# A change to a kernel

A Trainium2 kernel in raw Bass. Each change is traced through the code before it is run; then its result is given, and at the end why.

## The kernel

This version passes the check below. Parts that the changes do not touch are left out, as marked.

~~~python
from contextlib import ExitStack
import concourse.bass as bass
from concourse import mybir
ALU = mybir.AluOpType
ACT = mybir.ActivationFunctionType
AX = mybir.AxisListType
F32 = mybir.dt.float32
F32R = mybir.dt.float32r
BF16 = mybir.dt.bfloat16
I32 = mybir.dt.int32
U8 = mybir.dt.uint8
P = 128
# ... lines 13 to 15 left out
LEAK = 0.01
def since(eng, sem, count):
    if isinstance(count, int) and count <= 0:
        return
    eng.wait_ge(sem, count)
def quads(eng, n, body):
    for s in range(4):
        body(0, s)
    with eng.Fori(1, n // 4 - 1) as i:
        for s in range(4):
            body(i, s)
    for s in range(4):
        body(n // 4 - 1, s)
# ... lines 29 to 33 left out
def moe_attention(nc, x, cond, fside, mask, wt, wg, w_gate, w_up, w_down, sw_gate, sw_up, sw_down,
                  g_in, null_bias, wq, wkv, wo, g_out, out):
    NB, S, H = x.shape
    E, _, M = w_gate.shape
    G = cond.shape[1]
    SM = sw_gate.shape[1]
    KC = H // P
    MC = M // P
    NT = NB * S
# ... lines 43 to 48 stand in the diff
    ys_dram = nc.dram_tensor("ys_dram", (NSLOT * P, H), F32, kind="Internal").ap()
    base = (nc.sbuf_base + 31) // 32 * 32
    end = nc.sbuf_usable_end
    ctx = ExitStack()
# ... lines 53 to 56 left out
    def sb(where, name, shape, dt):
        size = {F32: 4, F32R: 4, I32: 4, BF16: 2, U8: 1}[dt]
        for d in shape[1:]:
            size *= d
        t = nc.alloc_sbuf_tensor_at(name, shape, dt, offset=cursor[where][1])
        cursor[where][1] += (size + 31) // 32 * 32
        assert cursor[where][1] <= end, (name, cursor[where][1] - end)
        return t
    EXPERT_BYTES = E * (KC * 2 * M + MC * H) * 4
    WORK_BYTES, ROUTE_BYTES = 44 * 1024, 14 * 1024 + 512
    SHARED_BYTES = 2 * (KC * 2 * SM + SM // P * H) * 4
# ... lines 68 to 75 left out
    region("attn_b", cursor["work"][0])
    region("attn_c", cursor["route"][0])
    wgu = sb("experts", "wgu", [P, E, KC, 2 * M], F32)
    wdn = sb("experts", "wdn", [P, E, MC, H], F32)
    raw = [sb("stage", f"raw{j}", [P, KC, SM], F32) for j in range(3)]
    sh_w = [[sb("shared", f"sw{j}{half}", [P, KC, SM], F32R) for half in "hl"] for j in range(3)]
    xb = sb("work", "xb", [P, 4, H], F32)
    xT0 = sb("work", "xT0", [P, 2, KC, P], F32)
    region("prep", cursor["work"][1])
    xTh = sb("work", "xTh", [P, 2, KC, P], F32R)
    xTl = sb("work", "xTl", [P, 2, KC, P], F32R)
    act_h = sb("work", "act_h", [P, 2, SM], F32)
    hTh = sb("work", "hTh", [P, KC, P], F32R)
    hTl = sb("work", "hTl", [P, KC, P], F32R)
    prep_end = cursor["work"][1]
# ... lines 91 to 96 stand in the diff
    ones_f = sb("route", "ones_f", [NB, P], F32)
    tok = sb("tiny", "tok", [P, NB], F32)
    rank8 = sb("route", "rank8", [P, E], F32)
# ... lines 100 to 102 left out
    wt_row = sb("route", "wt_row", [E, H], F32)
    wg_row = sb("route", "wg_row", [E, G], F32)
    cond_row = sb("route", "cond_row", [NB, G], F32)
    wtT = sb("route", "wtT", [P, KC, E], F32)
    wgT = sb("route", "wgT", [G, E], F32)
    condT = sb("route", "condT", [G, NB], F32)
    glog = sb("route", "glog", [NB, E], F32)
    gdiag = sb("route", "gdiag", [NB, NB, E], F32)
    r = {k: sb("route", "r_" + k, [P, NB, E], F32) for k in ("logit", "oh1", "oh2", "a", "b")}
    picks = sb("route", "picks", [P, NB, E], BF16)
    c = {k: sb("tiny", "c_" + k, [P, NB], F32) for k in ("max1", "max2", "t", "sum", "w1", "w2", "p")}
# ... lines 114 to 116 left out
    pos = sb("tiny", "pos", [P, NB, 2], I32)
    e_of_slot = sb("tiny", "e_of_slot", [P, 4 + NSLOT], I32)
    cur_pos = sb("tiny", "cur_pos", [P, 4, 2], I32)
    cur_tok = sb("tiny", "cur_tok", [P, 4, 1], F32)
    id_row = sb("tiny", "id_row", [NSLOT, P], F32)
    idx = sb("tiny", "idx", [P, NSLOT], I32)
    cur_idx = sb("tiny", "cur_idx", [P, 4, 1], I32)
    yb = mixb
    NH = null_bias.shape[0]
    D = G
# ... lines 127 to 173 left out
    spare = sb("tiny", "spare", [1, 6], F32)
    cur_y = sb("tiny", "cur_y", [P, 4, 2], I32)
    assert cursor["attn_c"][1] <= cursor["tiny"][0] and cursor["prep"][1] <= prep_end
    x1_dram = nc.dram_tensor("x1_dram", (NT, H), F32, kind="Internal").ap()
    ps = [ctx.enter_context(nc.psum_tensor(f"bank{j}", [P, 512], F32)) for j in range(8)]
    T_, H_, L_, D_ = ps[0], ps[1], ps[2], ps[3]
    GB, UB = ps[4:6], ps[6:8]
    names = {}
    def sem(name):
        names[name] = ctx.enter_context(nc.semaphore(name))
        return names[name]
    consts = sem("consts_written")
    small_in = sem("small_inputs_in")
    raw_in = [sem(f"shared_raw_in{j}") for j in range(3)]
    sh_hi, sh_lo = sem("shared_high_split"), sem("shared_low_split")
# ... lines 189 to 201 stand in the diff
    sg, lk, hd = sem("gate_scaled"), sem("leaky_done"), sem("hidden_done")
# ... lines 203 to 209 stand in the diff
    eht, ehc, edn, eyc = sem("e_h_turned"), sem("e_hT_copied"), sem("e_down_done"), sem("e_y_copied")
    ys_out = [sem(f"ys_stored{s}") for s in range(2)]
    N_FILLS, N_CONST = 5, 11
# ... lines 213 to 238 left out
    ORDER = (("x", "v", "k", "q0", "q1", "p0"), ("x", "v", "q2", "q3", "p0"))
    def event(i, s, what):
# ... lines 241 to 243 left out
        done = [(t, w) for t in range(4) for w in ORDER[t % 2] if 4 * i + t + ahead.get(w, 2) < NB]
# ... lines 245 to 247 left out
    def wait_apart(eng, sem, count, word):
        eng.wait_ge(sem, count)
        eng.memset(spare[:, word:word + 1], 0.0)
    N_ASMALL = 7
    def attention_sync(sp):
# ... lines 253 to 255 left out
        sp.dma_start(gout[:], g_out.rearrange("(a h) -> a h", a=1).to_broadcast([P, H])).then_inc(wo_in, 16)
        def load_mix(i, s):
# ... lines 258 to 262 left out
            sp.dma_start(x1[:, par, :], mix_dram[bass.ts(b, P), :]).then_inc(z_in[par], 16)
        def store_x1(i, s):
# ... lines 265 to 268 left out
            sp.dma_start(x1_dram[bass.ts(b, P), :], x1[:, par, :]).then_inc(x1_out[par], 16)
        def load_resid(i, s):
# ... lines 271 to 273 left out
            sp.dma_start(resid[:, par, :], x1_dram[bass.ts(b, P), :]).then_inc(rb_in[par], 16)
        def store_out(i, s):
# ... lines 276 to 279 left out
            sp.dma_start(out[bass.ds(b, 1)].rearrange("a s h -> (a s) h"), ob[:, par, :]).then_inc(o_out[par], 16)
# ... lines 281 to 299 left out
    def attention_gpsimd(pl):
        pl.wait_ge(bias_in, 16)
        pl.affine_select(out=bias[:], in_=bias[:], compare_op=ALU.is_ge, fill=NEG, base=0,
                         pattern=[[0, NH], [-1, P]], channel_multiplier=1).then_inc(a_const, 1)
        pl.memset(half_neg[:], -0.5).then_inc(a_const, 1)
        pl.memset(eps[:], EPS).then_inc(a_const, 1)
        pl.tensor_copy(ident_b[:], ident[:]).then_inc(a_const, 1)
# ... lines 307 to 312 left out
        pl.drain()
# ... lines 314 to 317 left out
        def gather(i, s):
# ... lines 319 to 328 left out
            if not (isinstance(i, int) and i == 0):
                pl.tensor_copy(cur_y[:, s, :], pos[:, bass.ds(b, 1), :].rearrange("p a b -> p (a b)"))
                pl.drain()
            for k, y in enumerate((y1, y2)):
                pl.indirect_dma_start(y[:, par, :], None, ys_dram,
                                      bass.IndirectOffsetOnAxis(ap=cur_y[:, s, k:k + 1], axis=0)).then_inc(y_in[par], 16)
        def scale_in(i, s):
# ... lines 336 to 339 left out
            pl.tensor_tensor(ln["ve"][:], ln["mv"][:, 1:2], eps[:], ALU.add).then_inc(ln_ve, 1)
            pl.wait_ge(ln_ve, b + 1)
            pl.tensor_tensor(ln["rs"][:], ln["ve"][:], half_neg[:], ALU.pow).then_inc(ln_rs, 1)
        def normal(i, s, hf):
# ... lines 344 to 346 left out
            pl.tensor_tensor(prob[:, hs, :], prob[:, hs, :],
                             a16["rs"][:, hs].unsqueeze(2).to_broadcast([P, NH // 2, P]), ALU.mult).then_inc(norm_ok, 1)
        def finish(i, s):
# ... lines 350 to 353 left out
            pl.tensor_tensor(fl["ve"][:], fl["mv"][:, 1:2], eps[:], ALU.add).then_inc(f_ve, 1)
# ... lines 355 to 357 left out
            pl.tensor_tensor(ob[:, par, :], ob[:, par, :], gout[:], ALU.mult).then_inc(f_g, 1)
            pl.wait_ge(f_g, b + 1)
            pl.wait_ge(rb_in[par], 8 * (b - par) + 16)
            pl.tensor_tensor(ob[:, par, :], ob[:, par, :], resid[:, par, :], ALU.add).then_inc(f_o, 1)
# ... lines 362 to 378 left out
    def wq_high(act, k):
        if k == 0:
            act.wait_ge(dd, NB)
        act.wait_ge(g8_ok, 1)
        act.wait_ge(wq_in[k % 2], 16 * (k // 2 + 1))
        act.activation(wqh[:, k, :], wq_raw[:, k % 2, :], ACT.Copy, scale=gin8[:, k:k + 1]).then_inc(wq_hi, 1)
# ... lines 385 to 388 left out
        act.activation(wkh[:, k, 3 * D:KW], wnull[:, k, :], ACT.Copy).then_inc(wk_hi, 1)
    def wq_low(dve, k):
        if k == 0:
            dve.wait_ge(a_small, 16 * N_ASMALL)
            dve.wait_ge(dd, NB)
            dve.tensor_scalar(gin8[:], gin[:], float(D) ** -0.5, None, ALU.mult).then_inc(g8_ok, 1)
# ... lines 395 to 397 left out
            dve.tensor_scalar(mneg[0:NB, :], mask_in[:].bitcast(U8), -1.0, -NEG, ALU.add, ALU.mult).then_inc(g8_ok, 1)
# ... lines 399 to 404 left out
        dve.scalar_tensor_tensor(null_tmp[:].rearrange("p (h d) -> p h d", d=D),
                                 wq_raw[:, k % 2, :].rearrange("p (h d) -> p h d", d=D), gin8[:, k:k + 1],
                                 nkb[:].unsqueeze(1).to_broadcast([P, NH, D]), ALU.mult, ALU.mult).then_inc(null_s, 1)
        dve.wait_ge(null_s, 2 * k + 1)
        dve.tensor_reduce(wnull[:, k, :], null_tmp[:].rearrange("p (h d) -> p h d", d=D), AX.X, ALU.add).then_inc(null_s, 1)
        dve.wait_ge(wq_hi, k + 1)
        dve.scalar_tensor_tensor(wql[:, k, :], wq_raw[:, k % 2, :], gin8[:, k:k + 1], wqh[:, k, :].bitcast(F32),
                                 ALU.mult, ALU.subtract).then_inc(wq_lo, 1)
# ... lines 413 to 419 left out
        dve.tensor_tensor(wkl[:, k, 3 * D:KW], wnull[:, k, :], wkh[:, k, 3 * D:KW].bitcast(F32),
                          ALU.subtract).then_inc(wk_lo, 1)
    SB = ps[0:4]
    OB = ps[4:6]
# ... lines 424 to 428 left out
    def evacuate(eng, kind):
        mine, done = (pj_hi, pj) if kind == "h" else (pj_lo, pj_hi)
        def bank(m, par):
            eng.wait_ge(done, m + 1)
            return AB[par]
        def x(i, s, m, par):
# ... lines 435 to 437 left out
            halves(eng, kind, xnh[:, q, :, cols], xnl[:, q, :, cols], src).then_inc(mine, 1)
# ... lines 439 to 456 left out
        def p0(i, s, m, par):
            halves(eng, kind, p0Th[:], p0Tl[:], bank(m, par)[:, 0:P]).then_inc(mine, 1)
        return x, v, k, q, p0
    def attention_scalar(act):
# ... lines 461 to 463 left out
        def exps(i, s, hf):
# ... lines 465 to 470 left out
            act.activation(a16["p0"][:, hs], a16["shift"][:, hs], ACT.Exp).then_inc(exp_d, 1)
        def pv(i, s):
# ... lines 473 to 475 left out
            for m in range(2):
# ... lines 477 to 480 left out
                act.activation(oTh[:, cs, :], OB[m][:].rearrange("p (c n) -> p c n", c=QC // 2), ACT.Copy).then_inc(pv_hi, 1)
        def turned(i, s):
            b = 4 * i + s
            for n in range(4):
                act.wait_ge(pt_d, 4 * b + n + 1)
                since(act, pv_d, 2 * b)
                act.activation(pTh[:, 4 * n:4 * n + 4, :], SB[n][:].rearrange("p (h n) -> p h n", h=4), ACT.Copy).then_inc(pt_hi, 1)
        def split_wo(n):
# ... lines 489 to 492 left out
            act.activation(woh[:, cs, :], wo_raw[:, cs, :], ACT.Copy).then_inc(wo_hi, 1)
        first(x, v, k, q, split_wo)
        act.wait_ge(nvw_done, 1)
        act.activation(woxh[0:NH, :], SB[0][0:NH, :], ACT.Copy).then_inc(wox_hi, 1)
# ... lines 497 to 533 left out
    def attention_vector(dve):
        dve.wait_ge(edn, NSLOT)
        x, v, k, q, p0 = evacuate(dve, "l")
        def norm_in(i, s):
# ... lines 538 to 542 left out
            dve.scalar_tensor_tensor(x1[:, par, :], y1[:, par, :], c["w1"][:, bass.ds(b, 1)], x1[:, par, :],
                                     ALU.mult, ALU.add).then_inc(ln_s, 1)
            dve.wait_ge(ln_s, 4 * b + 1)
            dve.scalar_tensor_tensor(x1[:, par, :], y2[:, par, :], c["w2"][:, bass.ds(b, 1)], x1[:, par, :],
                                     ALU.mult, ALU.add).then_inc(ln_s, 1)
# ... lines 548 to 551 left out
        def norm_apply(i, s):
# ... lines 553 to 556 left out
            dve.tensor_scalar(y1[:, par, :], x1[:, par, :], ln["mv"][:, 0:1], ln["rs"][:, 0:1],
                              ALU.subtract, ALU.mult).then_inc(xn_ok, 1)
        def scores(i, s, hf):
# ... lines 560 to 570 left out
            dve.scalar_tensor_tensor(a16["negm"][:, hs], a16["max"][:, hs], -1.0, nln[:, s, hs],
                                     ALU.mult, ALU.min).then_inc(neg_ok, 1)
            dve.wait_ge(neg_ok, 2 * b + hf + 1)
            dve.tensor_tensor(a16["shift"][:, hs], a16["negm"][:, hs], nln[:, s, hs], ALU.subtract).then_inc(shift_ok, 1)
        def sums(i, s, hf):
# ... lines 576 to 578 left out
            dve.tensor_tensor(a16["tot"][:, hs], a16["sum"][:, hs], a16["p0"][:, hs], ALU.add).then_inc(tot_ok, 1)
# ... lines 580 to 582 left out
            dve.tensor_tensor(p0pad[:, hs], a16["p0"][:, hs], a16["rs"][:, hs], ALU.mult).then_inc(p0_ok, 1)
# ... lines 584 to 600 left out
        def out_norm(i, s):
# ... lines 602 to 606 left out
            dve.tensor_scalar(ob[:, par, :], OB[0][:], fl["mv"][:, 0:1], fl["rs"][:, 0:1],
                              ALU.subtract, ALU.mult).then_inc(f_n, 1)
# ... lines 609 to 617 left out
        def between(n):
            if n < 4:
                (norm_apply if n % 2 else norm_in)(0, 2 + n // 2)
            if n >= 3:
                dve.wait_ge(wo_hi, n - 2)
                cs = slice(2 * (n - 3), 2 * (n - 2))
                dve.tensor_tensor(wol[:, cs, :], wo_raw[:, cs, :], woh[:, cs, :].bitcast(F32),
                                  ALU.subtract).then_inc(wo_lo, 1)
        first(x, v, k, q, between)
        dve.wait_ge(wox_hi, 1)
        dve.tensor_tensor(woxl[0:NH, :], SB[0][0:NH, :], woxh[0:NH, :].bitcast(F32), ALU.subtract).then_inc(wox_lo, 1)
# ... lines 629 to 650 left out
    def attention_tensor(pe):
# ... lines 652 to 654 left out
        def x(i, s, m, par):
# ... lines 656 to 658 left out
            for kk in range(KC):
                mm = pe.transpose(dst[:, kk * P:(kk + 1) * P], y1[:, j, kk * P:(kk + 1) * P], ident[:])
            mm.then_inc(pj, 1)
        def v(i, s, m, par):
            q_, cols = (s // 2) % 2, slice((s % 2) * P, (s % 2 + 1) * P)
            dst = bank(m, par)
            pe.wait_ge(pj_lo, m - 1 if isinstance(m, int) and m < FIRST else m)
            for kk in range(KC):
                mm = split3(pe, dst[:, 0:D + NH], (xnh[:, q_, kk, cols], xnl[:, q_, kk, cols]),
                            (wkh[:, kk, 2 * D:KW], wkl[:, kk, 2 * D:KW]), kk == 0, kk == KC - 1)
            mm.then_inc(pj, 1)
        def columns(dst, w, q_):
            for kk in range(KC):
                mm = split3(pe, dst, (w[0][:, kk, :], w[1][:, kk, :]), (xnh[:, q_, kk, :], xnl[:, q_, kk, :]),
# ... lines 673 to 677 left out
        def q(i, s, m, par, cc):
            dst = bank(m, par)
            for j in range(2):
                cols = slice((2 * cc + j) * P, (2 * cc + j + 1) * P)
                mm = columns(dst[:, j * 2 * P:(j + 1) * 2 * P], (wqh[:, :, cols], wql[:, :, cols]), (s // 2) % 2)
            mm.then_inc(pj, 1)
        def scores(i, s):
# ... lines 685 to 692 left out
            for n in range(4):
# ... lines 694 to 696 left out
                for cc in (2 * n, 2 * n + 1):
                    mm = split3(pe, SB[n][:, (cc % 2) * 2 * P:(cc % 2 + 1) * 2 * P],
# ... lines 699 to 701 left out
                mm.then_inc(sim_d, 1)
        def turn_probs(i, s):
            b = 4 * i + s
            for n in range(4):
                if n % 2 == 0:
                    pe.wait_ge(norm_ok, 2 * b + n // 2 + 1)
                for h in range(4 * n, 4 * n + 4):
                    mm = pe.transpose(SB[n][:, (h % 4) * P:(h % 4 + 1) * P], prob[:, h, :], ident[:])
                mm.then_inc(pt_d, 1)
# ... lines 711 to 713 left out
            pe.transpose(dst[:, 0:P], p0pad[:], ident[:]).then_inc(pj, 1)
        def pv(i, s):
# ... lines 716 to 718 left out
            for m in range(2):
# ... lines 720 to 723 left out
                for j in range(2):
                    hs = slice(8 * m + j, 8 * m + 8, 2)
                    mm = split3(pe, OB[m][:], (vzh[:, s, 2 * j:2 * j + 2, :].rearrange("p a d -> p (a d)"),
                                               vzl[:, s, 2 * j:2 * j + 2, :].rearrange("p a d -> p (a d)")),
                                (pTh[:, hs, :], pTl[:, hs, :]), j == 0, j == 1)
                mm.then_inc(pv_d, 1)
# ... lines 730 to 747 left out
        for cc in range(QC):
            mm = pe.matmul(SB[0][0:NH, :], nvsel[:, cc * NH:(cc + 1) * NH], wo_raw[:, cc, :],
                           start=(cc == 0), stop=(cc == QC - 1))
        mm.then_inc(nvw_done, 1)
# ... lines 752 to 755 left out
            projections(i, s, "vkq", v=v, k=k, q=q)
            out_projection(*at(i, s, -1))
            turn_probs(i, s)
# ... lines 759 to 764 stand in the diff
        pl.memset(below[:], 1.0).then_inc(consts, 1)
        pl.memset(ones_b[:], 1.0).then_inc(consts, 1)
        pl.memset(ones_f[:], 1.0).then_inc(consts, 1)
        pl.memset(zeros[:], 0.0).then_inc(consts, 1)
        pl.wait_ge(consts, N_FILLS)
        pl.affine_select(out=ident[:], in_=ident[:], compare_op=ALU.not_equal, fill=1.0, base=0,
                         pattern=[[-1, P]], channel_multiplier=1).then_inc(consts, 1)
        pl.affine_select(out=below[:], in_=below[:], compare_op=ALU.is_gt, fill=0.0, base=0,
                         pattern=[[1, P]], channel_multiplier=-1).then_inc(consts, 1)
        exact = dict(allow_small_or_imprecise_dtypes=True)
        pl.iota(tok[:], pattern=[[P, NB]], base=0, channel_multiplier=1, **exact).then_inc(consts, 1)
        pl.iota(rank8[:], pattern=[[-1, E]], base=E, channel_multiplier=0, **exact).then_inc(consts, 1)
        pl.iota(steps128[:], pattern=[[P, MAXT - 1]], base=P, channel_multiplier=0, **exact).then_inc(consts, 1)
        pl.iota(slots[:], pattern=[[1, NSLOT]], base=0, channel_multiplier=0, **exact).then_inc(consts, 1)
# ... lines 779 to 789 stand in the diff
        quads(pl, NB, scatter)
# ... lines 791 to 801 stand in the diff
        attention_gpsimd(pl)
    @block.sync
    def _(sp):
# ... lines 805 to 830 stand in the diff
        with nc.allow_non_contiguous_dma(reason="columns of a few hundred elements"):
            sp.dma_start(gin[:], g_in.rearrange("(k p) -> p k", p=P)).then_inc(a_small, 16)
            for j in range(2):
# ... lines 834 to 840 left out
        def store_y(i, s):
            n = 4 * i + s
            sp.wait_ge(eyc, n + 1)
            sp.dma_start(ys_dram[bass.ts(n, P), :], yb[:, s % 2, :]).then_inc(ys_out[s % 2], 16)
        for s in range(4):
            store_y(0, s)
        for k in range(KC):
            with sp.Fori(1 + 4 * k, 5 + 4 * k) as i:
# ... lines 849 to 858 left out
            sp.wait_ge(ys_out[s], 16 * (NSLOT // 2))
        attention_sync(sp)
    @block.scalar
# ... lines 862 to 907 stand in the diff
            since(act, egu, n - 1)
            act.activation(xT0[:, par], T_[:].rearrange("p (k n) -> p k n", k=KC), ACT.Copy).then_inc(exc, 1)
        def step2(i, s):
            n, par = 4 * i + s, s % 2
            if not (isinstance(i, int) and n == NSLOT - 1):
# ... lines 913 to 915 left out
            act.activation(eact[:, par, :], GB[par][:, 0:M], ACT.Copy, scale=LEAK).then_inc(esg, 1)
            ycopy(n - 1, 1 - par)
        def ycopy(n, par):
            if isinstance(n, int) and n < 0:
                return
            since(act, edn, n + 1)
            if isinstance(n, int) and n < 2:
# ... lines 923 to 925 left out
            act.activation(yb[:, par, :], UB[par][:], ACT.Copy).then_inc(eyc, 1)
# ... lines 927 to 929 left out
        for k in range(KC):
            with act.Fori(1 + 4 * k, 5 + 4 * k) as i:
# ... lines 932 to 938 left out
    @block.vector
    def _(dve):
        dve.wait_ge(prep_t, 1)
# ... lines 942 to 958 stand in the diff
            count[0] += 1
            dve.wait_ge(route_v, count[0])
        def over_e(v):
            return v.unsqueeze(2).to_broadcast([P, NB, E])
        def over_t(v):
            return v.unsqueeze(1).to_broadcast([P, NB, E])
        logit, oh1, oh2, ta, tb = (r[k][:] for k in ("logit", "oh1", "oh2", "a", "b"))
        dve.wait_ge(consts, N_CONST)
        dve.wait_ge(prep_t, 2)
        link(dve.tensor_copy(glog[:], ps[1][0:NB, 0:E]))
        dve.tensor_tensor(gdiag[:], ident[0:NB, 0:NB].unsqueeze(2).to_broadcast([NB, NB, E]),
# ... lines 970 to 989 stand in the diff
            dve.tensor_tensor(xTl[:, par], T_[:].rearrange("p (k n) -> p k n", k=KC), xTh[:, par].bitcast(F32),
                              ALU.subtract).then_inc(xlo, 1)
        def hlow(n):
            if isinstance(n, int) and n < 0:
                return
            since(dve, hhi, n + 1)
            dve.tensor_tensor(hTl[:], H_[:].rearrange("p (k n) -> p k n", k=KC), hTh[:].bitcast(F32),
                              ALU.subtract).then_inc(hlo, 1)
        def leaky(n, par):
            since(dve, sg, n + 1)
            dve.tensor_tensor(act_h[:, par, :], act_h[:, par, :], GB[par][:], ALU.max).then_inc(lk, 1)
        def hidden(n, par):
            since(dve, ud, n + 1)
            since(dve, lk, n + 1)
            dve.tensor_tensor(act_h[:, par, :], act_h[:, par, :], UB[par][:], ALU.mult).then_inc(hd, 1)
        def mix(n, par, slot):
            if isinstance(n, int) and n < 0:
                return
            since(dve, dd, n + 1)
# ... lines 1009 to 1015 stand in the diff
            leaky(n, par)
# ... lines 1017 to 1023 stand in the diff
            link(dve.tensor_tensor(c["w2"][:], c["t"][:], c["sum"][:], ALU.mult))
            link(dve.scalar_tensor_tensor(c["p"][:], c["sum"][:], TINY, c["w2"][:], ALU.add, ALU.add))
# ... lines 1026 to 1031 stand in the diff
            zero_col = small["z"][:, 0:1].to_broadcast([P, NB])
            for e in range(E):
                step = dve.tensor_tensor_scan(tb[:, :, e], ta[:, :, e], zero_col, 0.0, ALU.add, ALU.add)
            link(step)
            link(dve.tensor_copy(small["n"][:], tb[:, NB - 1, :]))
            link(dve.tensor_tensor(many[:], small["n"][:].unsqueeze(2).to_broadcast([P, E, MAXT - 1]),
                                   steps128[:].unsqueeze(1).to_broadcast([P, E, MAXT - 1]), ALU.is_gt))
            link(dve.tensor_reduce(small["tiles"][:], many[:], AX.X, ALU.add))
            link(dve.tensor_scalar(small["tiles"][:], small["tiles"][:], 1.0, None, ALU.add))
# ... lines 1041 to 1046 stand in the diff
            for k, oh in enumerate((oh1, oh2)):
                link(dve.tensor_tensor(ta, tb, oh, ALU.mult))
                link(dve.tensor_reduce(c["t"][:], ta, AX.X, ALU.add))
                step = dve.tensor_copy(pos[:, :, k], c["t"][:])
                if k:
                    step.then_inc(pos_ok, 1)
                else:
                    link(step)
            link(dve.tensor_tensor(per_slot[:], slots[:].unsqueeze(2).to_broadcast([P, NSLOT, E - 1]),
                                   small["ends"][:, 0:E - 1].unsqueeze(1).to_broadcast([P, NSLOT, E - 1]), ALU.is_ge))
            link(dve.tensor_reduce(many_flat, per_slot[:], AX.X, ALU.add))
            dve.tensor_copy(e_of_slot[:, 4:], many_flat).then_inc(route_v, 1)
# ... lines 1059 to 1077 stand in the diff
        def ehcopy(n, par):
            if isinstance(n, int) and n < 0:
                return
            since(dve, eht, n + 1)
            since(dve, edn, n - 1)
            dve.tensor_copy(ehT[:, par], H_[:, 0:M].rearrange("p (k n) -> p k n", k=MC)).then_inc(ehc, 1)
        def step2(i, s):
# ... lines 1085 to 1087 left out
            dve.tensor_tensor(eact[:, par, :], eact[:, par, :], GB[par][:, 0:M], ALU.max).then_inc(elk, 1)
            since(dve, elk, n + 1)
            dve.tensor_tensor(eact[:, par, :], eact[:, par, :], GB[par][:, M:2 * M], ALU.mult).then_inc(ehd, 1)
        for s in range(4):
            step2(0, s)
        for k in range(KC):
            with dve.Fori(1 + 4 * k, 5 + 4 * k) as i:
# ... lines 1095 to 1102 left out
    def _(pe):
        pe.wait_ge(consts, N_CONST)
        pe.wait_ge(small_in, 16 * N_SMALL)
        for k in range(KC):
            pe.transpose(ps[0][:, k * E:(k + 1) * E], wt_row[:, k * P:(k + 1) * P], ident[0:E, 0:E])
# ... lines 1108 to 1149 stand in the diff
        def turn_h(n, par):
            if isinstance(n, int) and n < 0:
                return
            since(pe, hd, n + 1)
            since(pe, hlo, n)
            for k in range(KC):
                mm = pe.transpose(H_[:, k * P:(k + 1) * P], act_h[:, par, k * P:(k + 1) * P], ident[:])
            mm.then_inc(ht, 1)
        def project(bank, par, w):
            for k in range(KC):
                mm = split3(pe, bank[:], (xTh[:, par, k], xTl[:, par, k]), (w[0][:, k], w[1][:, k]),
                            k == 0, k == KC - 1)
            return mm
        def down(n):
            if isinstance(n, int) and n < 0:
                return
            since(pe, hlo, n + 1)
            since(pe, mixed, n)
            for k in range(KC):
# ... lines 1169 to 1204 stand in the diff
            since(pe, exc, n)
            for k in range(KC):
                mm = pe.transpose(T_[:, k * P:(k + 1) * P], xb[:, s, k * P:(k + 1) * P], ident[:])
            mm.then_inc(ext, 1)
        def eturn_h(n, par):
            if isinstance(n, int) and n < 0:
# ... lines 1211 to 1213 left out
            for k in range(MC):
                mm = pe.transpose(H_[:, k * P:(k + 1) * P], eact[:, par, k * P:(k + 1) * P], ident[:])
            mm.then_inc(eht, 1)
        def edown(n, par, e):
            if isinstance(n, int) and n < 0:
# ... lines 1219 to 1221 left out
            for k in range(MC):
                mm = pe.matmul(UB[par][:], ehT[:, par, k], wdn[:, bass.ds(e, 1), k, :].rearrange("p a n -> p (a n)"),
                               start=(k == 0), stop=(k == MC - 1))
            mm.then_inc(edn, 1)
        def expert(n):
            return pe.value_load(e_of_slot[0:1, bass.ds(4 + n, 1)], min_val=0, max_val=E - 1)
        def step2(i, s, e_prev):
            n, par = 4 * i + s, s % 2
            if not (isinstance(i, int) and n == NSLOT - 1):
                eturn(i + (s == 3), (s + 1) % 4)
            e = expert(n)
            if s == 0 and not (isinstance(i, int) and i == 0):
# ... lines 1234 to 1236 left out
            for k in range(KC):
                if k == KC // 2:
                    eturn_h(n - 1, 1 - par)
                mm = pe.matmul(GB[par][:], xT0[:, par, k], wgu[:, bass.ds(e, 1), k, :].rearrange("p a n -> p (a n)"),
                               start=(k == 0), stop=(k == KC - 1))
            mm.then_inc(egu, 1)
            edown(n - 1, 1 - par, e_prev)
# ... lines 1244 to 1253 stand in the diff
        quads(pe, NSLOT, body)
        edown_h = (NSLOT - 1) % 2
        eturn_h(NSLOT - 1, edown_h)
# ... lines 1257 to 1279 left out
~~~

## The check

Each version is built for the chip and then run in the instruction-level simulator with its race detector on. The run must end, and the outputs must be finite and agree with the reference within bounds. A version can fail by a data race, a semaphore race, a deadlock, NaN or inf, wrong values, a read of memory that it has not written, or a refusal by the build. The simulator fills memory that was never written with NaN and refuses most reads of bytes that still belong to an earlier tile. The race detector takes semaphore waits and drains, with what follows from them, as order. Queue order serves between TensorE's matmuls and transposes, except in the row-tile case below; on another engine it does not order a compute instruction's write after an earlier compute instruction's read, whatever the distance. It also counts as data races, when nothing orders them, two engines on one PSUM bank and 32-partition quadrant, reads included; two matmuls from different row tiles of one tiling mode into one bank and quadrant; and two Pool instructions in which different Q7 cores both read or both write the same 16 partitions, the cores being counted from each operand's start partition. A wait on an engine's compute instruction covers its earlier compute instructions. Most reads of SBUF or PSUM bytes last written under another tensor's name are refused, padding included.

## Change 1, to the kernel above

~~~diff
--- before.py
+++ after.py
@@ -43,6 +43,8 @@
     NSLOT = 2 * NT // P + E
     NSLOT = (NSLOT + 3) // 4 * 4
     MAXT = NT // P
+    EARLY = 12
+    AHEAD = NB - 2 * EARLY
     x_flat = x.rearrange("b s h -> (b s) h")
     mix_dram = nc.dram_tensor("mix_dram", (NT, H), F32, kind="Internal").ap()
     ids_dram = nc.dram_tensor("ids_dram", (NSLOT * P, 1), F32, kind="Internal").ap()
@@ -91,6 +93,7 @@
     mixb = sb("work", "mixb", [P, 2, H], F32)
     eact = sb("work", "eact", [P, 2, M], F32)
     ehT = sb("work", "ehT", [P, 2, MC, P], F32)
+    xe = sb("work", "xe", [P, 2, H], F32)
     ident = sb("tiny", "ident", [P, P], F32)
     below = sb("route", "below", [P, P], BF16)
     ones_b = sb("route", "ones_b", [P, P], BF16)
@@ -189,13 +192,13 @@
     prep_t, prep_c = sem("router_weights_turned"), sem("router_weights_copied")
     experts_in = sem("expert_weights_in")
     x_in = [sem(f"x_tile_in{s}") for s in range(4)]
-    t0, c0 = sem("p0_turned"), [sem("p0_copied_even"), sem("p0_copied_odd")]
-    lg = sem("p0_logits_done")
+    xe_in = [sem(f"late_tile_in{s}") for s in range(2)]
+    et, ec, elg = sem("late_turned"), sem("late_copied"), sem("late_logits_done")
+    raw_ok, lg = sem("early_xT_copied"), sem("early_logits_done")
     route_v, picks_ok, ranks_ok = sem("route_step"), sem("picks_ready"), sem("ranks_done")
     exp_ok, soft_ok = sem("route_exp_done"), sem("route_shift_ready")
     pos_ok = sem("positions_ready")
     ids_zero, ids_row_in, ids_T, idx_ok = sem("ids_cleared"), sem("ids_row_in"), sem("ids_turned"), sem("idx_ready")
-    scat_c = sem("scatter_columns_copied")
     scat = [sem(f"scattered{s}") for s in range(4)]
     xt, xhi, xlo = sem("x_turned"), sem("xT_high"), sem("xT_low")
     gd, ud, dd = sem("gate_done"), sem("up_done"), sem("down_done")
@@ -203,7 +206,6 @@
     ht, hhi, hlo = sem("h_turned"), sem("hT_high"), sem("hT_low")
     mixed = sem("mix_ready")
     mix_out = [sem(f"mix_stored{s}") for s in range(2)]
-    gath_c = sem("gather_column_copied")
     gath = [sem(f"gathered{s}") for s in range(4)]
     ext, exc = sem("e_x_turned"), sem("e_xT_copied")
     egu, esg, elk, ehd = sem("e_gate_up_done"), sem("e_gate_scaled"), sem("e_leaky_done"), sem("e_hidden_done")
@@ -759,6 +761,21 @@
         quads(pe, NB, slot)
         pv(NB // 4 - 1, 3)
         out_projection(NB // 4 - 1, 3)
+    def shared_steps(eng, step, after=lambda t: None):
+        for s in range(4):
+            step(0, s, True)
+        with eng.Fori(1, EARLY // 4) as i:
+            for s in range(4):
+                step(i, s, True)
+        for s in range(4):
+            step(EARLY // 4, s, False)
+            after(EARLY + s)
+        with eng.Fori(EARLY // 4 + 1, NB // 4 - 1) as i:
+            for s in range(4):
+                step(i, s, False)
+        for s in range(4):
+            step(NB // 4 - 1, s, False)
+            after(NB - 4 + s)
     @block.gpsimd
     def _(pl):
         pl.memset(ident[:], 0.0).then_inc(consts, 1)
@@ -779,11 +796,12 @@
         pl.wait_ge(pos_ok, 1)
         pl.wait_ge(ids_zero, 16)
         def scatter(i, s):
-            t = 4 * i + s
-            since(pl, scat[s], 32 * i)
-            pl.tensor_copy(cur_pos[:, s, :], pos[:, bass.ds(t, 1), :].rearrange("p a b -> p (a b)"))
-            pl.tensor_copy(cur_tok[:, s, :], tok[:, bass.ds(t, 1)]).then_inc(scat_c, 1)
-            pl.drain()
+            if s == 0:
+                for q in range(4):
+                    since(pl, scat[q], 32 * i)
+                pl.tensor_copy(cur_pos[:], pos[:, bass.ds(4 * i, 4), :])
+                pl.tensor_copy(cur_tok[:].rearrange("p a b -> p (a b)"), tok[:, bass.ds(4 * i, 4)])
+                pl.drain()
             for k in range(2):
                 pl.indirect_dma_start(ids_dram, bass.IndirectOffsetOnAxis(ap=cur_pos[:, s, k:k + 1], axis=0),
                                       cur_tok[:, s, :], None).then_inc(scat[s], 16)
@@ -791,11 +809,14 @@
         pl.wait_ge(idx_ok, 1)
         def gather(i, s):
             n = 4 * i + s
+            if s == 0:
+                for q in range(4):
+                    since(pl, gath[q], 16 * i)
+                pl.tensor_copy(cur_idx[:].rearrange("p a b -> p (a b)"), idx[:, bass.ds(n, 4)])
+                pl.drain()
             since(pl, ext, n - 3)
             if isinstance(i, int) and i == 0:
-                pl.wait_ge(mixed, NB)
-            pl.tensor_copy(cur_idx[:, s, :], idx[:, bass.ds(n, 1)]).then_inc(gath_c, 1)
-            pl.drain()
+                pl.wait_ge(mixed, NB - 3 + s)
             pl.indirect_dma_start(xb[:, s, :], None, x_flat,
                                   bass.IndirectOffsetOnAxis(ap=cur_idx[:, s, :], axis=0)).then_inc(gath[s], 16)
         quads(pl, NSLOT, gather)
@@ -805,26 +826,36 @@
         sp.dma_start(wt_row[:], wt).then_inc(small_in, 16)
         sp.dma_start(wg_row[:], wg).then_inc(small_in, 16)
         sp.dma_start(cond_row[:], cond).then_inc(small_in, 16)
-        def load0(i, s):
-            since(sp, t0, 4 * i + s - 3)
-            sp.dma_start(xb[:, s, :], x[bass.ds(4 * i + s, 1)].rearrange("a s h -> (a s) h")).then_inc(x_in[s], 16)
-        quads(sp, NB, load0)
+        def load_late(m):
+            since(sp, et, m - 1)
+            sp.dma_start(xe[:, m % 2, :], x[EARLY + m]).then_inc(xe_in[m % 2], 16)
+        load_late(0)
+        load_late(1)
+        for s in range(4):
+            sp.dma_start(xb[:, s, :], x[s]).then_inc(x_in[s], 16)
+        for m in range(2, AHEAD + 2):
+            load_late(m)
         sp.wait_ge(consts, N_CONST)
         sp.dma_start(ids_dram.rearrange("(a b) o -> a (b o)", b=P), zeros[0:NSLOT, :]).then_inc(ids_zero, 16)
-        for s in range(4):
-            sp.wait_ge(t0, NB - 3 + s)
-            sp.dma_start(xb[:, s, :], x[s]).then_inc(x_in[s], 16)
         def store_mix(i, s):
             t = 4 * i + s
             sp.wait_ge(mixed, t + 1)
             sp.dma_start(mix_dram[bass.ts(t, P), :], mixb[:, s % 2, :]).then_inc(mix_out[s % 2], 16)
             if not (isinstance(i, int) and i == NB // 4 - 1):
                 sp.dma_start(xb[:, s, :], x[bass.ds(t + 4, 1)].rearrange("a s h -> (a s) h")).then_inc(x_in[s], 16)
-            elif s == 0:
+        for t in range(EARLY):
+            store_mix(t // 4, t % 4)
+            if AHEAD + 2 + t < NB - EARLY:
+                load_late(AHEAD + 2 + t)
+        with sp.Fori(EARLY // 4, NB // 4 - 1) as i:
+            for s in range(4):
+                store_mix(i, s)
+        for s in range(4):
+            store_mix(NB // 4 - 1, s)
+            if s == 0:
                 for q in range(4):
                     sp.wait_ge(scat[q], 2 * 16 * NB // 4)
                 sp.dma_start(id_row[:], ids_dram.rearrange("(a b) o -> a (b o)", b=P)).then_inc(ids_row_in, 16)
-        quads(sp, NB, store_mix)
         sp.wait_ge(idx_ok, 1)
         sp.wait_ge(dd, NB)
         sp.dma_start(bias[:], fside.rearrange("h i j -> i h j")).then_inc(bias_in, 16)
@@ -862,46 +893,54 @@
     def _(act):
         for j, w in enumerate((sw_gate, sw_up, sw_down)):
             act.dma_start(raw[j][:], w.rearrange("(k p) n -> p k n", p=P)).then_inc(raw_in[j], 16)
-        def copy0(i, s):
-            if s % 2:
-                return
-            t = 4 * i + s
-            since(act, t0, t + 1)
-            since(act, lg, t - 1)
-            act.activation(xT0[:, 0], ps[s % 2][:].rearrange("p (k n) -> p k n", k=KC), ACT.Copy).then_inc(c0[0], 1)
-        quads(act, NB, copy0)
-        for j in range(3):
-            act.wait_ge(raw_in[j], 16)
-            act.activation(sh_w[j][0][:], raw[j][:], ACT.Copy).then_inc(sh_hi, 1)
+        def late_copy(m):
+            act.wait_ge(et, m + 1)
+            since(act, elg, m)
+            act.activation(xT0[:, 1], T_[:].rearrange("p (k n) -> p k n", k=KC), ACT.Copy).then_inc(ec, 1)
+        for m in range(AHEAD):
+            late_copy(m)
+            if m % 2 and m // 2 < 3:
+                act.wait_ge(raw_in[m // 2], 16)
+                act.activation(sh_w[m // 2][0][:], raw[m // 2][:], ACT.Copy).then_inc(sh_hi, 1)
+        def xhigh(n, par):
+            since(act, xt, n + 1)
+            since(act, ud, n - 1)
+            act.activation(xTh[:, par], T_[:].rearrange("p (k n) -> p k n", k=KC), ACT.Copy).then_inc(xhi, 1)
+        def raw_copy(n):
+            since(act, lg, n)
+            act.activation(xT0[:, 0], T_[:].rearrange("p (k n) -> p k n", k=KC), ACT.Copy).then_inc(raw_ok, 1)
+        def step1(i, s, early):
+            n, par = 4 * i + s, s % 2
+            last = isinstance(i, int) and n == NB - 1
+            if not last:
+                xhigh(n + 1, 1 - par)
+            if early:
+                raw_copy(n + 1)
+            since(act, gd, n + 1)
+            since(act, ht, n - 1)
+            act.activation(act_h[:, par, :], GB[par][:], ACT.Copy, scale=LEAK).then_inc(sg, 1)
+            if early:
+                late_copy(AHEAD + n)
+            hhigh(n - 1)
+        def hhigh(n):
+            if isinstance(n, int) and n < 0:
+                return
+            since(act, ht, n + 1)
+            since(act, dd, n)
+            act.activation(hTh[:], H_[:].rearrange("p (k n) -> p k n", k=KC), ACT.Copy).then_inc(hhi, 1)
+        def after1(t):
+            if t == EARLY + 2:
+                act.wait_ge(soft_ok, 1)
+                act.activation(r["a"][:], r["b"][:], ACT.Exp).then_inc(exp_ok, 1)
+                act.activation(c["t"][:], c["p"][:], ACT.Exp).then_inc(exp_ok, 1)
+        xhigh(0, 0)
+        raw_copy(0)
         act.wait_ge(sh_lo, 3)
         for e in range(E):
             for j, w in enumerate((w_gate, w_up)):
                 act.dma_start(wgu[:, e, :, j * M:(j + 1) * M], w[e].rearrange("(k p) m -> p k m", p=P)).then_inc(experts_in, 16)
             act.dma_start(wdn[:, e], w_down[e].rearrange("(k p) n -> p k n", p=P)).then_inc(experts_in, 16)
-        def xhigh(n, par):
-            since(act, xt, n + 1)
-            since(act, ud, n - 1)
-            act.activation(xTh[:, par], T_[:].rearrange("p (k n) -> p k n", k=KC), ACT.Copy).then_inc(xhi, 1)
-        def step1(i, s):
-            n, par = 4 * i + s, s % 2
-            last = isinstance(i, int) and n == NB - 1
-            if not last:
-                xhigh(n + 1, 1 - par)
-            since(act, gd, n + 1)
-            since(act, ht, n - 1)
-            act.activation(act_h[:, par, :], GB[par][:], ACT.Copy, scale=LEAK).then_inc(sg, 1)
-            hhigh(n - 1)
-        def hhigh(n):
-            if isinstance(n, int) and n < 0:
-                return
-            since(act, ht, n + 1)
-            since(act, dd, n)
-            act.activation(hTh[:], H_[:].rearrange("p (k n) -> p k n", k=KC), ACT.Copy).then_inc(hhi, 1)
-        act.wait_ge(soft_ok, 1)
-        act.activation(r["a"][:], r["b"][:], ACT.Exp).then_inc(exp_ok, 1)
-        act.activation(c["t"][:], c["p"][:], ACT.Exp).then_inc(exp_ok, 1)
-        xhigh(0, 0)
-        quads(act, NB, step1)
+        shared_steps(act, step1, after1)
         hhigh(NB - 1)
         def excopy(n, par):
             since(act, ext, n + 1)
@@ -942,17 +981,6 @@
         dve.tensor_copy(wtT[:], ps[0][:, 0:KC * E].rearrange("p (k e) -> p k e", k=KC)).then_inc(prep_c, 1)
         dve.tensor_copy(wgT[:], ps[1][0:G, 0:E]).then_inc(prep_c, 1)
         dve.tensor_copy(condT[:], ps[1][0:G, E:E + NB]).then_inc(prep_c, 1)
-        def copy0(i, s):
-            if s % 2 == 0:
-                return
-            t = 4 * i + s
-            since(dve, t0, t + 1)
-            since(dve, lg, t - 1)
-            dve.tensor_copy(xT0[:, 1], ps[s % 2][:].rearrange("p (k n) -> p k n", k=KC)).then_inc(c0[1], 1)
-        quads(dve, NB, copy0)
-        for j in range(3):
-            dve.wait_ge(sh_hi, j + 1)
-            dve.tensor_tensor(sh_w[j][1][:], raw[j][:], sh_w[j][0][:].bitcast(F32), ALU.subtract).then_inc(sh_lo, 1)
         count = [0]
         def link(ins):
             ins.then_inc(route_v, 1)
@@ -970,20 +998,27 @@
                           glog[:].unsqueeze(1).to_broadcast([NB, NB, E]), ALU.mult).then_inc(prep_c, 1)
         dve.wait_ge(prep_t, 3)
         link(dve.tensor_copy(ta, ps[1][:, 0:NB * E].rearrange("p (t e) -> p t e", e=E)))
-        link(dve.tensor_tensor(tb, L_[:, 0:NB * E].rearrange("p (t e) -> p t e", e=E), ta, ALU.add))
-        link(dve.tensor_scalar(logit, tb, 0.5, None, ALU.mult))
+        for j in range(3):
+            dve.wait_ge(sh_hi, j + 1)
+            dve.tensor_tensor(sh_w[j][1][:], raw[j][:], sh_w[j][0][:].bitcast(F32), ALU.subtract).then_inc(sh_lo, 1)
         def first_of(onehot, values, top):
             link(dve.tensor_reduce(top, values, AX.X, ALU.max))
             link(dve.tensor_tensor(ta, values, over_e(top), ALU.is_equal))
             link(dve.tensor_tensor(ta, ta, over_t(rank8[:]), ALU.mult))
             link(dve.tensor_reduce(c["t"][:], ta, AX.X, ALU.max))
             link(dve.tensor_tensor(onehot, ta, over_e(c["t"][:]), ALU.is_equal))
-        first_of(oh1, logit, c["max1"][:])
-        link(dve.scalar_tensor_tensor(tb, oh1, -3.0e38, logit, ALU.mult, ALU.add))
-        first_of(oh2, tb, c["max2"][:])
-        dve.tensor_tensor(picks[:], oh1, oh2, ALU.add).then_inc(picks_ok, 1)
-        link(dve.tensor_tensor(tb, logit, over_e(c["max1"][:]), ALU.subtract))
-        dve.tensor_tensor(c["p"][:], c["max2"][:], c["max1"][:], ALU.subtract).then_inc(soft_ok, 1)
+        def first_pick():
+            dve.wait_ge(lg, EARLY)
+            dve.wait_ge(elg, NB - EARLY)
+            link(dve.tensor_tensor(tb, L_[:, 0:NB * E].rearrange("p (t e) -> p t e", e=E), ta, ALU.add))
+            link(dve.tensor_scalar(logit, tb, 0.5, None, ALU.mult))
+            first_of(oh1, logit, c["max1"][:])
+        def second_pick():
+            link(dve.scalar_tensor_tensor(tb, oh1, -3.0e38, logit, ALU.mult, ALU.add))
+            first_of(oh2, tb, c["max2"][:])
+            dve.tensor_tensor(picks[:], oh1, oh2, ALU.add).then_inc(picks_ok, 1)
+            link(dve.tensor_tensor(tb, logit, over_e(c["max1"][:]), ALU.subtract))
+            dve.tensor_tensor(c["p"][:], c["max2"][:], c["max1"][:], ALU.subtract).then_inc(soft_ok, 1)
         def xlow(n, par):
             since(dve, xhi, n + 1)
             since(dve, ud, n - 1)
@@ -1009,7 +1044,7 @@
             if not (isinstance(n, int) and n < 2):
                 dve.wait_ge(mix_out[par], 8 * (n - par))
             dve.tensor_tensor(mixb[:, par, :], xb[:, slot, :], D_[:], ALU.add).then_inc(mixed, 1)
-        def step1(i, s):
+        def step1(i, s, early):
             n, par = 4 * i + s, s % 2
             if not (isinstance(i, int) and n == NB - 1):
                 xlow(n + 1, 1 - par)
@@ -1017,7 +1052,7 @@
             hlow(n - 1)
             hidden(n, par)
             mix(n - 1, 1 - par, (s + 3) % 4)
-        def slots_of_tokens():
+        def weights_of_tokens():
             dve.wait_ge(exp_ok, 2)
             link(dve.tensor_reduce(c["sum"][:], ta, AX.X, ALU.add))
             link(dve.reciprocal(c["sum"][:], c["sum"][:]))
@@ -1026,6 +1061,7 @@
             link(dve.reciprocal(c["p"][:], c["p"][:]))
             link(dve.tensor_tensor(c["w1"][:], c["sum"][:], c["p"][:], ALU.mult))
             link(dve.tensor_tensor(c["w2"][:], c["w2"][:], c["p"][:], ALU.mult))
+        def expert_bases():
             dve.wait_ge(ranks_ok, 1)
             link(dve.tensor_copy(ta, L_[:, NB * E:2 * NB * E].rearrange("p (t e) -> p t e", e=E)))
             link(dve.memset(small["z"][:], 0.0))
@@ -1041,6 +1077,7 @@
             link(dve.tensor_tensor_scan(small["ends"][:], small["tiles"][:], small["z"][:], 0.0, ALU.add, ALU.add))
             link(dve.tensor_tensor(small["base"][:], small["ends"][:], small["tiles"][:], ALU.subtract))
             link(dve.tensor_scalar(small["base"][:], small["base"][:], float(P), None, ALU.mult))
+        def slots_of_tokens():
             link(dve.tensor_tensor(tb, tb, ta, ALU.subtract))
             link(dve.tensor_tensor(ta, tb, over_t(small["base"][:]), ALU.add))
             link(dve.tensor_tensor(tb, ta, L_[:, 0:NB * E].rearrange("p (t e) -> p t e", e=E), ALU.add))
@@ -1059,19 +1096,20 @@
             count[0] += 1
         many_flat = many[:].rearrange("p a b -> p (a b)")[:, 0:NSLOT]
         xlow(0, 0)
-        for s in range(2):
-            step1(0, s)
-        slots_of_tokens()
-        for s in range(2, 4):
-            step1(0, s)
-        with dve.Fori(1, NB // 4 - 1) as i:
-            for s in range(4):
-                step1(i, s)
-        for s in range(4):
-            step1(NB // 4 - 1, s)
-            if s == 2:
+        def after1(t):
+            if t == EARLY:
+                first_pick()
+            if t == EARLY + 1:
+                second_pick()
+            if t == EARLY + 2:
+                weights_of_tokens()
+                expert_bases()
+            if t == EARLY + 3:
+                slots_of_tokens()
+            if t == NB - 2:
                 dve.wait_ge(ids_T, 1)
                 dve.tensor_copy(idx[:], L_[:, 0:NSLOT]).then_inc(idx_ok, 1)
+        shared_steps(dve, step1, after1)
         hlow(NB - 1)
         mix(NB - 1, (NB - 1) % 2, 3)
         names["route_total"] = count[0]
@@ -1108,42 +1146,37 @@
         pe.transpose(ps[1][0:G, 0:E], wg_row[:], ident[0:E, 0:E])
         pe.transpose(ps[1][0:G, E:E + NB], cond_row[:], ident[0:NB, 0:NB]).then_inc(prep_t, 1)
         pe.wait_ge(prep_c, 3)
-        def turn0(i, s):
-            t = 4 * i + s
-            pe.wait_ge(x_in[s], 16 * (i + 1))
-            since(pe, c0[s % 2], 2 * i + s // 2)
+        def late_turn(m, par):
+            pe.wait_ge(xe_in[par], 8 * (m - par) + 16)
             for k in range(KC):
-                mm = pe.transpose(ps[s % 2][:, k * P:(k + 1) * P], xb[:, s, k * P:(k + 1) * P], ident[:])
-            mm.then_inc(t0, 1)
-        def logits0(i, s):
-            if isinstance(i, int) and i < 0:
-                return
-            t = 4 * i + s
-            pe.wait_ge(c0[s % 2], 2 * i + s // 2 + 1)
+                mm = pe.transpose(T_[:, k * P:(k + 1) * P], xe[:, par, k * P:(k + 1) * P], ident[:])
+            mm.then_inc(et, 1)
+        def logits(t, buf, done):
             o = L_[:, bass.ds(t * E, E)]
             for k in range(KC):
-                mm = pe.matmul(o, xT0[:, s % 2, k, :], wtT[:, k, :], start=(k == 0), stop=(k == KC - 1))
-            mm.then_inc(lg, 1)
-        def step0(i, s):
-            turn0(i, s)
-            if s:
-                logits0(i, s - 1)
-            else:
-                logits0(i - 1, 3)
-        quads(pe, NB, step0)
-        logits0(NB // 4 - 1, 3)
-        pe.wait_ge(c0[1], NB // 2)
-        pe.matmul(ps[1][0:NB, 0:E], condT[:], wgT[:], start=True, stop=True).then_inc(prep_t, 1)
-        pe.wait_ge(prep_c, 4)
-        pe.matmul(ps[1][:, 0:NB * E], ones_f[:], gdiag[:].rearrange("p t e -> p (t e)"),
-                  start=True, stop=True).then_inc(prep_t, 1)
+                mm = pe.matmul(o, xT0[:, buf, k, :], wtT[:, k, :], start=(k == 0), stop=(k == KC - 1))
+            mm.then_inc(done, 1)
+        for m in range(AHEAD):
+            since(pe, ec, m)
+            late_turn(m, m % 2)
+            if m == 0:
+                pe.matmul(H_[0:NB, 0:E], condT[:], wgT[:], start=True, stop=True).then_inc(prep_t, 1)
+            if m == 2:
+                pe.wait_ge(prep_c, 4)
+                pe.matmul(H_[:, 0:NB * E], ones_f[:], gdiag[:].rearrange("p t e -> p (t e)"),
+                          start=True, stop=True).then_inc(prep_t, 1)
+            pe.wait_ge(ec, m + 1)
+            logits(EARLY + m, 1, elg)
         pe.wait_ge(route_v, 2)
-        def turn(i, s):
+        def turn(i, s, early):
             n = 4 * i + s
-            pe.wait_ge(x_in[s], 16 * (NB // 4 + i + 1))
+            pe.wait_ge(x_in[s], 16 * (i + 1))
             since(pe, xlo, n)
-            if isinstance(n, int) and n == 0:
-                pe.wait_ge(c0[0], NB // 2)
+            if early:
+                since(pe, ec, AHEAD if isinstance(n, int) and n == 0 else AHEAD - 1 + n)
+            elif isinstance(n, int) and n == EARLY + 1:
+                pe.wait_ge(ec, NB - EARLY)
+                pe.wait_ge(raw_ok, EARLY + 1)
             for k in range(KC):
                 mm = pe.transpose(T_[:, k * P:(k + 1) * P], xb[:, s, k * P:(k + 1) * P], ident[:])
             mm.then_inc(xt, 1)
@@ -1169,36 +1202,39 @@
                 mm = split3(pe, D_[:], (hTh[:, k], hTl[:, k]), (sh_w[2][0][:, k], sh_w[2][1][:, k]),
                             k == 0, k == KC - 1)
             mm.then_inc(dd, 1)
-        def step1(i, s):
+        def step1(i, s, early):
             n, par = 4 * i + s, s % 2
+            if early:
+                since(pe, raw_ok, n + 1)
+                logits(n, 0, lg)
             if not (isinstance(i, int) and n == NB - 1):
-                turn(i + (s == 3), (s + 1) % 4)
+                turn(i + (s == 3), (s + 1) % 4, early)
             since(pe, xlo, n + 1)
             since(pe, lk, n - 1)
             project(GB[par], par, sh_w[0]).then_inc(gd, 1)
+            if early:
+                pe.wait_ge(xlo, n + 2)
+                pe.wait_ge(raw_ok, n + 2)
+                late_turn(AHEAD + n, par)
             turn_h(n - 1, 1 - par)
             since(pe, hd, n - 1)
             project(UB[par], par, sh_w[1]).then_inc(ud, 1)
+            if early:
+                pe.wait_ge(ec, AHEAD + n + 1)
+                logits(EARLY + AHEAD + n, 1, elg)
             down(n - 1)
-        pe.wait_ge(sh_lo, 3)
-        turn(0, 0)
-        for s in range(4):
-            step1(0, s)
-            if s == 0:
+        def after1(t):
+            if t == EARLY + 2:
                 pe.wait_ge(picks_ok, 1)
                 pe.matmul(L_[:, 0:NB * E], below[:], picks[:].rearrange("p t e -> p (t e)"), start=True, stop=True)
                 pe.matmul(L_[:, NB * E:2 * NB * E], ones_b[:], picks[:].rearrange("p t e -> p (t e)"),
                           start=True, stop=True).then_inc(ranks_ok, 1)
-        with pe.Fori(1, NB // 4 - 1) as i:
-            for s in range(4):
-                step1(i, s)
-        for s in range(4):
-            step1(NB // 4 - 1, s)
-            if s == 1:
+            if t == NB - 2:
                 pe.wait_ge(ids_row_in, 16)
                 pe.transpose(L_[:, 0:NSLOT], id_row[:], ident[0:NSLOT, 0:NSLOT]).then_inc(ids_T, 1)
-        turn_h(NB - 1, (NB - 1) % 2)
-        down(NB - 1)
+        turn(0, 0, True)
+        pe.wait_ge(sh_lo, 3)
+        shared_steps(pe, step1, after1)
         def eturn(i, s):
             n = 4 * i + s
             pe.wait_ge(gath[s], 16 * (i + 1))
@@ -1244,10 +1280,12 @@
             return e
         pe.wait_ge(experts_in, 16 * 3 * E)
         pe.wait_ge(route_v, names["route_total"])
-        since(pe, xlo, NB)
+        pe.wait_ge(xlo, NB)
+        eturn(0, 0)
+        turn_h(NB - 1, (NB - 1) % 2)
+        down(NB - 1)
         pe.wait_ge(hlo, NB)
         pe.wait_ge(hd, NB)
-        eturn(0, 0)
         held = [None]
         def body(i, s):
             held[0] = step2(i, s, held[0])
~~~

### Trace

1. The hunks in order.
   - Constants: `EARLY = 12`, `AHEAD = NB - 2 * EARLY`.
   - SBUF: `xe` [P, 2, H] added to "work".
   - Semaphores: `t0`, `c0`, `scat_c`, `gath_c` go; `xe_in`, `et`, `ec`, `elg`, `raw_ok` come.
   - `shared_steps`: a loop with early trips, a middle, and a tail with `after`.
   - Pool: scatter and gather copy four columns at once; gather waits `mixed` per slot.
   - Sync: late tiles go to `xe`, the first four tiles to `xb`, and later loads are mixed with `store_mix`.
   - Scalar: `late_copy` and `raw_copy` read `T_` into `xT0`; the exps move into `after1`.
   - Vector: the routing is split into pieces run after chosen steps.
   - Tensor: `late_turn` and `logits`; gate logits go to `H_`; `eturn(0, 0)` moves.

2. Counts. Prelude late tiles are m = 0..AHEAD-1; step n adds m = AHEAD+n for n = 0..11, so the total is AHEAD+12 = NB-EARLY. Tiles EARLY+m end at NB-1. Raw tiles 0..11 fill the rest through `logits(n, 0, lg)`. `raw_copy` runs for 0..12, and tile 12 is a spare copy. `first_pick` waits `lg` 12 and `elg` NB-EARLY, both reached. The column count in `L_` agrees.

3. Space. `xe` adds 2*H*4 bytes per partition, 4 KiB at H = 512 (UB is copied whole into `yb`). No sum of the whole work total is formed; the growth is small.

4. Late loads. `load_late(m)` waits `et` ≥ m-1, so the earlier transpose of the same `xe` half has finished. Prelude loads end at m = AHEAD+1, needing `et` = AHEAD, which the prelude reaches. At t = 0 the store loop loads m = AHEAD+2 after `mixed` 1 with `et` ≥ AHEAD+1, met by step 0's `late_turn(AHEAD)`. Step 2 needs it; `mixed` 1 comes from Vector's step 1, whose inputs PE issues by the end of step 1. No cycle. `pe.wait_ge(xe_in[par], 8 * (m - par) + 16)` gives 16, 16, 32, 32: one load in flight per semaphore, since the next waits for the turn.

5. Prelude on `T_`. PE waits `ec` ≥ m before `late_turn(m)`, and Scalar waits `et` m+1 and `elg` m before copying. One engine at a time on bank 0; `xT0[:, 1]` is free before it is rewritten. `H_` is written at m == 0 after `prep_c` 3, read into `glog`, and rewritten after `prep_c` 4. The second write follows `gdiag`, which Vector makes after the linked `glog` copy. Closed. `route_v` 2 covers the read of the second result, so bank 1 is clear for `turn_h`.

6. Progress at the start. Scalar makes `sh_hi` at m = 1, 3, 5; Vector, after `prep_t` 3, makes `sh_lo` 3. PE issues `turn(0, 0, True)` before its `sh_lo` wait, so Scalar's `xhigh(0, 0)` and `raw_copy(0)` can run, and then its own `sh_lo` wait. No hang.

7. Does anything separate the readers of `T_` in the first step? After `turn(0, 0, True)`:
   - Scalar: `xhigh(0, 0)` reads `T_`, increments `xhi` to 1. Next on Scalar, `raw_copy(0)`: `since(act, lg, n)` with n = 0 returns with no wait, then `act.activation(xT0[:, 0], T_[:]...)` reads all of bank 0.
   - Vector: `xlow(0, 0)`: `since(dve, xhi, n + 1)` waits `xhi` 1, `since(dve, ud, n - 1)` returns; then `dve.tensor_tensor(xTl[:, par], T_[:]...)` reads all of bank 0.
   Both become ready on the same event, `xhi` = 1. Vector's read waits for no `raw_ok`; Scalar's waits for no `xlo`. PE later waits `xlo` and `raw_ok` both, protecting its own write but not the two reads from each other.

8. Could an earlier Vector task push `xlow(0)` behind `raw_copy(0)` through a semaphore? Vector's last preceding waits are `sh_hi` 3, from Scalar's prelude before `xhigh(0)`. They say nothing of `raw_copy`. Scalar's `sh_lo` wait stands after `raw_copy(0)`. So the pair is unordered.

9. A middle trip, step n = 5. Scalar runs `xhigh(6, 0)`, then `raw_copy(6)` after `lg` ≥ 6. PE issues `logits(5)` before `turn(6)`, so `lg` 6 is independent of `xlow(6)`. Vector's `xlow(6)` waits `xhi` 7 and `ud` 5, neither implying `raw_copy(6)`. The same overlap. At the last early trip, n = 11, `raw_copy(12)` and `xlow(12)` repeat it. The Trainium skill's PSUM page says ScalarE read with VectorE read on one bank and quadrant raises the collision error, and that the hardware does not arbitrate. The check counts reads too.

10. The other new uses of `T_`. `late_turn(AHEAD + n)` waits `xlo` n+2 and `raw_ok` n+2, hence after both readers. The next early turn waits `ec` AHEAD+n+1 for the preceding late copy: with argument n+1 the line gives AHEAD-1+(n+1) = AHEAD+n, the count after step n-1's late copy. Correct. The turn of tile 13 waits `ec` NB-EARLY and `raw_ok` 13.

11. PE and Scalar order in an early step. Scalar's `late_copy(AHEAD+n)` follows the `sg` copy, which needs `gd` n+1, issued by PE before `late_turn`. `turn_h(n-1)` needs `hd` n from Vector's previous step. No cycle appears.

12. Remaining hunks. Pool's grouped copies wait all four `scat` or `gath` counts of the prior round before rewriting, then drain before the DMA. Gather slot s waits `mixed` NB-3+s, covering tile NB-4+s in that slot. `eturn(0, 0)` waits `xlo` NB before writing `T_`. `first_pick` reads `L_` after all logits, and the rank matmuls follow `picks_ok`, itself after that read.

13. Forecast: numbers and progress look sound, but Scalar's `raw_copy` and Vector's `xlow` read PSUM bank 0 over all quadrants with only `xhi` before both. This occurs from tile 0 on every schedule as an unordered pair, so a data race is expected first.

Verdict before the run: it fails with a data race (chance of passing: 5 in 100).

### Result

The version failed with a data race.

~~~text
PsumBankConflict: PSUM bank conflict (core 0): DVE READ(bank0) and the earlier Activation READ(bank0) both use PSUM bank 0, partitions 0-31, and nothing orders them: the earlier instruction is Activation instruction #16 and engine DVE is only synchronized with Activation instructions through #15.
Prior Instruction I-1549 : ACT Activation out=[dt.float32@xT0_61_set:[[1024, 128], [1, 512]]] in=[dt.float32@bank0_set:[[512, 128], [1, 512]], 0, 1, 0] func=ActivationFunctionType.Copy  update:S[early_xT_copied]++1
Current Instruction I-2947 : DVE TensorTensor wait:S[xT_high]>=1 out=[dt.float32r@xTl_63_set:[[1024, 128], [1, 512]]] in=[dt.float32@bank0_set:[[512, 128], [1, 512]], dt.float32@xTh_62_set:[[1024, 128], [1, 512]]] op=AluOpType.subtract  update:S[xT_low]++1
  Fil
~~~

## Why change 1 failed

Another version passed the same check. Against the failing version:

~~~diff
--- before.py
+++ after.py
@@ -814,7 +814,9 @@
                     since(pl, gath[q], 16 * i)
                 pl.tensor_copy(cur_idx[:].rearrange("p a b -> p (a b)"), idx[:, bass.ds(n, 4)])
                 pl.drain()
-            since(pl, ext, n - 3)
+            if not (isinstance(n, int) and n < 4):
+                pl.wait_ge(ext, n - 3)
+                pl.tensor_tensor(spare[:, s:s + 1], ident[0:1, 0:1], ident[0:1, 0:1], ALU.mult)
             if isinstance(i, int) and i == 0:
                 pl.wait_ge(mixed, NB - 3 + s)
             pl.indirect_dma_start(xb[:, s, :], None, x_flat,
@@ -907,15 +909,16 @@
             since(act, ud, n - 1)
             act.activation(xTh[:, par], T_[:].rearrange("p (k n) -> p k n", k=KC), ACT.Copy).then_inc(xhi, 1)
         def raw_copy(n):
+            since(act, xt, n + 1)
             since(act, lg, n)
             act.activation(xT0[:, 0], T_[:].rearrange("p (k n) -> p k n", k=KC), ACT.Copy).then_inc(raw_ok, 1)
         def step1(i, s, early):
             n, par = 4 * i + s, s % 2
             last = isinstance(i, int) and n == NB - 1
+            if early:
+                raw_copy(n + 1)
             if not last:
                 xhigh(n + 1, 1 - par)
-            if early:
-                raw_copy(n + 1)
             since(act, gd, n + 1)
             since(act, ht, n - 1)
             act.activation(act_h[:, par, :], GB[par][:], ACT.Copy, scale=LEAK).then_inc(sg, 1)
@@ -933,8 +936,8 @@
                 act.wait_ge(soft_ok, 1)
                 act.activation(r["a"][:], r["b"][:], ACT.Exp).then_inc(exp_ok, 1)
                 act.activation(c["t"][:], c["p"][:], ACT.Exp).then_inc(exp_ok, 1)
+        raw_copy(0)
         xhigh(0, 0)
-        raw_copy(0)
         act.wait_ge(sh_lo, 3)
         for e in range(E):
             for j, w in enumerate((w_gate, w_up)):
~~~

After `turn(0, 0, True)` fills bank 0, Scalar runs `xhigh(0, 0)` and then `raw_copy(0)`, and both read `T_`. `xhi` is raised by `xhigh`. `xlow(0, 0)` waits for `xhi` 1 and also reads `T_`. That wait covers Scalar only through `xhigh`, the message's Activation #15. `raw_copy(0)`, #16, comes later and raises only `raw_ok`, on which `xlow` does not wait. PE waits on both `xlo` and `raw_ok` before it rewrites the bank, but that does not order the two reads against each other.

In the starting kernel `xhigh` was Scalar's only read of `T_` in a shared-expert step, so `xhi` sufficed.

The repair puts `raw_copy` before `xhigh` at the start and in `step1`, with `since(act, xt, n + 1)` in `raw_copy`, now the first reader. A wait on `xhi` then covers the earlier `raw_copy`, which cures the overlap. The passing version also changes Pool's `gather`, where a `tensor_tensor` into `spare` now follows the `ext` wait. That hunk touches neither read of `T_`, and the runs do not show whether it was needed.

The deciding rule is that two engines may not use one PSUM bank and quadrant unordered, reads included. The check and the message state it. The Trainium skill's PSUM page agrees: ScalarE and VectorE reads of one bank and quadrant raise a collision error and mostly return wrong data. A run on a chip would be exposed to both where the reads overlap (not run).

The trace in hindsight. Step 7 decided it, and step 8 closed the escape. Step 7 is false in one phrase: "Both become ready on the same event, `xhi` = 1". `raw_copy(0)` has no wait, since `lg` 0 returns at once; it merely follows `xhigh(0, 0)` on Scalar's queue. Only `xlow` waits for `xhi` 1. Step 13 repeats this with "only `xhi` before both". The finding stands. The result confirms the tile 0 pair; the repeats named in step 9 were not run. Step 3 formed no sum of the work total. The passing version settles, for the simulator, the progress and counts of steps 4, 6, 10 and 11.

To carry over. When a change adds a second read of a PSUM bank after the instruction whose semaphore another engine's read waits on, check that this wait covers the new read too. A later writer that waits for both readers does not order the readers against each other.
